# A change to a kernel

A Trainium2 kernel in raw Bass for eight cores. Each change is traced through the code before it is run; then its result is given, and at the end why.

## The inputs

From the reference program:

~~~python
kernel_name = 'mk_seq_preln_d1_jaxref_1024_f81518'
def setup_inputs(seed: int = 0):
    np.random.seed(seed)
    _w = jnp.asarray
    def _L0_attn_setup():
        import jax, jax.numpy as jnp
        import numpy as np
        EPS = 1e-08
        key = jax.random.key(seed)
        k0, k1, k2, k3 = jax.random.split(key, 4)
        B, S, D = (8, 2048, 1024)
        scale = 1.0 / np.sqrt(D)
        x = jax.random.normal(k0, (B, S, D), dtype=jnp.float32)
        Wq = jax.random.normal(k1, (D, D), dtype=jnp.float32) * scale
        Wk = jax.random.normal(k2, (D, D), dtype=jnp.float32) * scale
        Wv = jax.random.normal(k3, (D, D), dtype=jnp.float32) * scale
        return {'x': x, 'Wq': Wq, 'Wk': Wk, 'Wv': Wv}
    _L0_attn_in = _L0_attn_setup()
    def _L0_ffn_setup():
        import jax, jax.numpy as jnp
        import numpy as np
        BLOCK = 16
        _GRID = jnp.array([0.0, 0.5, 1.0, 1.5, 2.0, 3.0, 4.0, 6.0], dtype=jnp.float32)
        _MID = jnp.array([0.25, 0.75, 1.25, 1.75, 2.5, 3.5, 5.0], dtype=jnp.float32)
        def fp4_quant_dequant(x):
            shape = x.shape
            xb = x.reshape(shape[:-1] + (shape[-1] // BLOCK, BLOCK))
            scale = jnp.max(jnp.abs(xb), axis=-1, keepdims=True) / 6.0
            scale = jnp.maximum(scale, jnp.float32(1e-12))
            xn = xb / scale
            idx = jnp.searchsorted(_MID, jnp.abs(xn))
            q = _GRID[idx] * jnp.sign(xn) * scale
            return q.reshape(shape)
        def fp4_linear(x, w):
            xq = fp4_quant_dequant(x)
            wq = fp4_quant_dequant(w)
            return jnp.einsum('bsk,nk->bsn', xq, wq)
        key = jax.random.key(seed)
        k1, k2, k3, k4 = jax.random.split(key, 4)
        H, I = (1024, 2816)
        x = jax.random.normal(k1, (4, 4096, H), dtype=jnp.float32)
        w_gate = jax.random.normal(k2, (I, H), dtype=jnp.float32) * 0.02
        w_up = jax.random.normal(k3, (I, H), dtype=jnp.float32) * 0.02
        w_down = jax.random.normal(k4, (H, I), dtype=jnp.float32) * 0.02
        return {'x': x, 'w_gate': w_gate, 'w_up': w_up, 'w_down': w_down}
    _L0_ffn_in = _L0_ffn_setup()
    _d = {
        "L0_attn_x": _L0_attn_in["x"],
        "L0_attn_Wq": _L0_attn_in["Wq"],
        "L0_attn_Wk": _L0_attn_in["Wk"],
        "L0_attn_Wv": _L0_attn_in["Wv"],
        "L0_ffn_w_gate": _L0_ffn_in["w_gate"],
        "L0_ffn_w_up": _L0_ffn_in["w_up"],
        "L0_ffn_w_down": _L0_ffn_in["w_down"],
    }
    _x0 = _d["L0_attn_x"]
    _d["L0_attn_x"] = jax.random.normal(jax.random.fold_in(jax.random.key(seed), 1), (32, 2048, 1024), dtype=_x0.dtype)
    del _x0
    return _d
~~~

## The kernel

This version passes the check below. Parts that the changes do not touch are left out, as marked.

~~~python
import numpy as np
import ml_dtypes
import contextlib
import concourse.bass as bass
import concourse.mybir as mybir
from concourse.bass_utils import run_bass_kernel_spmd
dt = mybir.dt
F32, F16, I16 = dt.float32, dt.float16, dt.int16
ALU = mybir.AluOpType
ACT = mybir.ActivationFunctionType
AX = mybir.AxisListType
D = 1024
DFF = 2816
NCORES = 8
_c = np.float64(np.pi) / 512.0
PI_HI = float(np.float32(_c))
PI_LO = float(np.float32(_c - np.float64(np.float32(_c))))
SIXTH = 1.0 / 6.0
V_TH = [(0.25, 0.5), (0.75, 0.5)]
S_TH = [1.25, 1.75, 2.5, 3.5, 5.0]
SCALE_UP = 16384.0
ACT_CONSTS = [1e-5, 1e-8, -1.0, -0.5, -1.25, -1.75, -2.5, -3.5, -5.0]
_CONST_CACHE = {}
def host_consts():
# ... lines 25 to 30 left out
    ms = ((-ef + 512) % 1024) - 512
    mc[mc == -512] = 0
    ms[ms == -512] = 0
    MF = np.concatenate([mc, ms[:, 1:512]], axis=1).astype(np.int16)
    MA = np.ascontiguousarray(MF.T)
    aw = np.full(1024, 2.0 / 1024.0, dtype=np.float32)
    aw[0] = 1.0 / 1024.0
    aw[512] = 1.0 / 1024.0
    AW = np.ascontiguousarray(aw.reshape(8, 128).T)
    t = np.arange(128)
    U = (t[:, None] <= t[None, :]).astype(np.float16)
    ONESROW = np.ones((1, 128), dtype=np.float16)
    IDENT = np.eye(128, dtype=np.float16)
    _CONST_CACHE.update(MF=MF, MA=MA, AW=AW, U=U, ONESROW=ONESROW, IDENT=IDENT)
    return _CONST_CACHE
def build(nb, seq):
    NT = nb * (seq // 128)
    NCH = seq // 128
    rows = nb * seq
    nc = bass.Bass("TRN2", target_bir_lowering=False)
    h_x = nc.dram_tensor("x", [rows, D], F32, kind="ExternalInput").ap()
    h_wq = nc.dram_tensor("wq", [D, D], F32, kind="ExternalInput").ap()
    h_wk = nc.dram_tensor("wk", [D, D], F32, kind="ExternalInput").ap()
    h_wv = nc.dram_tensor("wv", [D, D], F32, kind="ExternalInput").ap()
    h_wg = nc.dram_tensor("wg", [DFF, D], F32, kind="ExternalInput").ap()
    h_wu = nc.dram_tensor("wu", [DFF, D], F32, kind="ExternalInput").ap()
    h_wd = nc.dram_tensor("wd", [D, DFF], F32, kind="ExternalInput").ap()
    h_mf = nc.dram_tensor("mf", [D, D], I16, kind="ExternalInput").ap()
    h_ma = nc.dram_tensor("ma", [D, D], I16, kind="ExternalInput").ap()
    h_aw = nc.dram_tensor("aw", [128, 8], F32, kind="ExternalInput").ap()
    h_u = nc.dram_tensor("u", [128, 128], F16, kind="ExternalInput").ap()
    h_ones = nc.dram_tensor("onesrow", [1, 128], F16, kind="ExternalInput").ap()
    h_id = nc.dram_tensor("ident", [128, 128], F16, kind="ExternalInput").ap()
    h_out = nc.dram_tensor("out", [rows, D], F32, kind="ExternalOutput").ap()
    h_x2 = nc.dram_tensor("x2spill", [rows, D], F32, kind="Internal").ap()
    h_wgq = nc.dram_tensor("wgq", [DFF, D], F16, kind="Internal").ap()
    h_wuq = nc.dram_tensor("wuq", [DFF, D], F16, kind="Internal").ap()
    h_wdq = nc.dram_tensor("wdq", [D, DFF], F16, kind="Internal").ap()
    es = contextlib.ExitStack()
    SB = lambda n, s, d=F32: es.enter_context(nc.sbuf_tensor(n, s, d))
    SEM = lambda n: es.enter_context(nc.semaphore(n))
    cpool = SB("cpool", [128, len(ACT_CONSTS)])
    for i, v in enumerate(ACT_CONSTS):
        nc.const_aps.register(F32, v, cpool[:, i:i + 1])
    u16 = SB("u16", [128, 128], F16)
    ones16 = SB("ones16", [1, 128], F16)
    onescol = SB("onescol", [128, 1], F16)
    id16 = SB("id16", [128, 128], F16)
    aw_sb = SB("aw_sb", [128, 8])
    mhalf = SB("mhalf", [128, 1])
    x2_sb = [SB(f"x2_{r}", [128, D]) for r in range(2)]
    PSA = [es.enter_context(nc.psum_tensor(f"psa{i}", [128, D], F32))
           for i in range(3)]
    PSD = es.enter_context(nc.psum_tensor("psd", [128, D], F32))
    PST = PSD[:, 0:512].bitcast(F16)
    PSC = PSD[:, 512:1024]
    scopeA = es.enter_context(contextlib.ExitStack())
    SA = lambda n, s, d=F32: scopeA.enter_context(nc.sbuf_tensor(n, s, d))
    G16 = {k: SA(f"g16_{k}", [128, 8 * D], F16) for k in "qkv"}
    A16 = SA("a16", [128, 8 * D], F16)
    x_sb = [SA(f"x_{r}", [128, D]) for r in range(2)]
    xln = [SA(f"xln_{r}", [128, D], F16) for r in range(2)]
    xlnT = [SA(f"xlnT_{r}", [128, D], F16) for r in range(2)]
    fqh = [SA(f"fqh_{r}", [128, D], F16) for r in range(2)]
    fk16 = SA("fk16", [128, D], F16)
    fq16 = SA("fq16", [128, D], F16)
    fkh = [SA(f"fkh_{r}", [128, D], F16) for r in range(2)]
    fv_s = [SA(f"fv_{r}", [128, D], F16) for r in range(2)]
    z_s = [SA(f"z_{r}", [128, D], F16) for r in range(2)]
    w_s = [SA(f"w_{r}", [128, D], F16) for r in range(2)]
    wT = [SA(f"wT_{r}", [128, D], F16) for r in range(2)]
    zt = [[SA(f"zt_{r}_{i}", [128, 511], F16) for i in range(3)] for r in range(2)]
    wt = [[SA(f"wt_{r}_{i}", [128, 511], F16) for i in range(3)] for r in range(2)]
    uu2 = [SA(f"uu_{r}", [128, D]) for r in range(2)]
    nn = {k: [SA(f"nn_{k}{r}", [128, 513], F16) for r in range(2)] for k in "qk"}
    stats = [SA(f"stats_{r}", [128, 12]) for r in range(2)]
    mv = [SA(f"mv_{r}", [128, 2]) for r in range(2)]
    vtmp = [SA(f"vtmp_{r}", [128, 1]) for r in range(2)]
    rln = [SA(f"rln_{r}", [128, 1]) for r in range(2)]
    chi = SA("chi", [1, nb * D], F16)
    clo = SA("clo", [1, nb * D], F16)
    with contextlib.ExitStack() as scopeP:
        SP = lambda n, s, d=F32: scopeP.enter_context(nc.sbuf_tensor(n, s, d))
        F16b = SP("f16b", [128, 8 * D], F16)
        W16 = SP("w16b", [128, 8 * D], F16)
        wraw = SP("wraw_0", [128, D])
        angb = SP("angb", [128, D])
        mfs = [SP(f"mfs_{r}", [128, D], I16) for r in range(2)]
    qraw = [SA(f"qraw_{i}", [128, D]) for i in range(2)]
    qbm = SA("qbm", [128, 64])
    qinv = SA("qinv", [128, 64])
    qsd = SA("qsd", [128, 64])
    q16b = SA("q16b", [128, D], F16)
    lbq = [SA(f"lbq_{i}", [128, D], F16) for i in range(5)]
    scopeA.close()
    wjobs = []
    for h_w, h_q, nrow in ((h_wg, h_wgq, 22), (h_wu, h_wuq, 22)):
        for i in range(nrow):
            wjobs.append((h_w, h_q, i, 0, D))
    for i in range(8):
        for cc_ in range(3):
            off = cc_ * D
            wjobs.append((h_wd, h_wdq, i, off, min(D, DFF - off)))
    NW = len(wjobs)
    s_const, s_ld, s_ang, s_sin, s_asc = map(SEM, ("const", "ld", "ang", "sin", "asc"))
    s_mf = [SEM("mf0"), SEM("mf1")]
    s_wraw, s_w16, s_gpe, s_g = map(SEM, ("wraw", "w16", "gpe", "g"))
    s_x = [SEM("xld0"), SEM("xld1")]
    s_bn, s_rs, s_xln, s_xadd = map(SEM, ("bn", "rs", "xln", "xadd"))
    s_tr, s_xlnT, s_kv, s_q = map(SEM, ("tr", "xlnT", "kv", "q"))
    s_fk, s_fv, s_fq = map(SEM, ("fk", "fv", "fq"))
    s_n = {"k": SEM("nk"), "q": SEM("nq")}
    s_u = {"k": SEM("uk"), "q": SEM("uq")}
    s_fh = {"k": SEM("fkh"), "q": SEM("fqh")}
    s_z, s_cum, s_psc, s_chi, s_clo = map(SEM, ("z", "cum", "psc", "chi", "clo"))
    s_w, s_wtr, s_wT, s_ir, s_x2 = map(SEM, ("w", "wtr", "wT", "ir", "x2"))
    s_x2st = [SEM("x2st0"), SEM("x2st1")]
    s_qld = [SEM("qld0"), SEM("qld1")]
    s_qs, s_lad, s_sign, s_qst = map(SEM, ("qs", "lad", "sign", "qst"))
    NL = 17
    def ladder(v, which, wid, nb16, src3, s_lad_, base, inv, sd, out3, bufs, s_sg, sg_val):
        ah, b1, b2, b3, b4 = bufs
        bc = lambda a: a.unsqueeze(2).broadcast_to((128, nb16, 16))
        a3 = lambda tens: tens[:, 0:wid].rearrange("p (b k) -> p b k", k=16)
        a2 = lambda tens: tens[:, 0:wid]
        if which in (0, 1):
            v.tensor_tensor(a3(ah), src3, bc(inv), ALU.mult).then_inc(s_lad_, 1)
            v.wait_ge(s_lad_, base + 1)
            v.scalar_tensor_tensor(a2(ah), a2(ah), -1.0, a2(ah), ALU.mult,
                                   ALU.max).then_inc(s_lad_, 1)
        if which in (0, 2):
            v.wait_ge(s_lad_, base + 2)
            v.tensor_scalar(a2(b3), a2(ah), 1.25, 0.5, ALU.is_gt, ALU.mult).then_inc(s_lad_, 1)
            v.tensor_scalar(a2(b4), a2(ah), 1.75, 0.5, ALU.is_gt, ALU.mult).then_inc(s_lad_, 1)
            v.wait_ge(s_lad_, base + 4)
            v.tensor_tensor(a2(b3), a2(b3), a2(b4), ALU.add).then_inc(s_lad_, 1)
            v.tensor_scalar(a2(b1), a2(ah), 0.25, 0.5, ALU.is_gt, ALU.mult).then_inc(s_lad_, 1)
            v.tensor_scalar(a2(b2), a2(ah), 0.75, 0.5, ALU.is_gt, ALU.mult).then_inc(s_lad_, 1)
            v.wait_ge(s_lad_, base + 7)
            v.tensor_tensor(a2(b1), a2(b1), a2(b2), ALU.add).then_inc(s_lad_, 1)
            v.wait_ge(s_lad_, base + 8)
            v.tensor_scalar(a2(b2), a2(ah), 2.5, 1.0, ALU.is_gt, ALU.mult).then_inc(s_lad_, 1)
            v.tensor_scalar(a2(b4), a2(ah), 3.5, 1.0, ALU.is_gt, ALU.mult).then_inc(s_lad_, 1)
            v.wait_ge(s_lad_, base + 10)
            v.tensor_tensor(a2(b2), a2(b2), a2(b4), ALU.add).then_inc(s_lad_, 1)
            v.wait_ge(s_lad_, base + 11)
            v.tensor_scalar(a2(b4), a2(ah), 5.0, 2.0, ALU.is_gt, ALU.mult).then_inc(s_lad_, 1)
            v.wait_ge(s_lad_, base + 12)
            v.tensor_tensor(a2(b2), a2(b2), a2(b4), ALU.add).then_inc(s_lad_, 1)
            v.wait_ge(s_lad_, base + 13)
            v.tensor_tensor(a2(b1), a2(b1), a2(b2), ALU.add).then_inc(s_lad_, 1)
            v.wait_ge(s_lad_, base + 14)
            v.tensor_tensor(a2(b1), a2(b1), a2(b3), ALU.add).then_inc(s_lad_, 1)
        if which in (0, 3):
            v.wait_ge(s_sg, sg_val)
            v.tensor_tensor(a3(b2), a3(b2), bc(sd), ALU.mult).then_inc(s_lad_, 1)
            v.wait_ge(s_lad_, base + 16)
            v.tensor_tensor(out3, a3(b1), a3(b2), ALU.mult).then_inc(s_lad_, 1)
    def b3d(ap):
        return ap.rearrange("p (b k) -> p b k", k=16)
    scopeB = es.enter_context(contextlib.ExitStack())
    SB2 = lambda n, s, d=F32: scopeB.enter_context(nc.sbuf_tensor(n, s, d))
    WgT = SB2("wgT", [128, 8 * DFF], F16)
    WuT = SB2("wuT", [128, 8 * DFF], F16)
    WdT = SB2("wdT", [128, 22 * D], F16)
    NX = 4
    xr = [SB2(f"xr_{i}", [128, D]) for i in range(NX)]
    st2 = [SB2(f"st2_{r}", [128, 12]) for r in range(2)]
    mv2 = [SB2(f"mv2_{r}", [128, 2]) for r in range(2)]
    ve2 = [SB2(f"ve2_{r}", [128, 1]) for r in range(2)]
    rs2 = [SB2(f"rs2_{r}", [128, 1]) for r in range(2)]
    nm2 = [SB2(f"nm2_{r}", [128, 1]) for r in range(2)]
    xf = SB2("xf", [128, D])
    xbm = SB2("xbm", [128, 64])
    xsd = SB2("xsd", [128, 64])
    xiv = SB2("xiv", [128, 64])
    xn = SB2("xn", [128, D], F16)
    xq = [SB2(f"xq_{r}", [128, D], F16) for r in range(2)]
    xqT = [SB2(f"xqT_{r}", [128, 8, 128], F16) for r in range(2)]
    sil = [SB2(f"sil_{i}", [128, 512]) for i in range(3)]
    hf = [SB2(f"hf_{m}", [128, 1024]) for m in range(3)]
    hbm = SB2("hbm", [128, 64])
    hsd = SB2("hsd", [128, 64])
    hiv = SB2("hiv", [128, 64])
    hn = SB2("hn", [128, 1024], F16)
    hq = [SB2(f"hq_{m}", [128, 1024], F16) for m in range(2)]
    hqT = [SB2(f"hqT_{r}", [128, 22, 128], F16) for r in range(2)]
    JCH = [(o, min(512, DFF - o)) for o in range(0, DFF, 512)]
    SEC = [(0, 1024), (1024, 1024), (2048, 768)]
    NJ = len(JCH)
    s_wl = SEM("wl")
    s_xr = [SEM(f"xr{i}") for i in range(NX)]
    s_bn2, s_rs2, s_xf = map(SEM, ("bn2", "rs2", "xf"))
    s_xqz = SEM("xqz")
    s_xqT = [SEM(f"xqT{r}") for r in range(2)]
    s_hqT = [[SEM(f"hqT{r}{m}") for m in range(3)] for r in range(2)]
    s_gu, s_sil, s_h, s_hqz = map(SEM, ("gu", "sil", "h", "hqz"))
    s_dn, s_res = map(SEM, ("dn", "res"))
    s_out = [SEM(f"out{i}") for i in range(NX)]
    def trow(t):
        return (t % nb) * seq + (t // nb) * 128
    def ffn_sync(sp):
        n = 0
        for kk in range(8):
            for dst, h_q in ((WgT, h_wgq), (WuT, h_wuq)):
                sp.dma_start(dst[:, kk * DFF:(kk + 1) * DFF],
                             h_q[0:DFF, kk * 128:(kk + 1) * 128],
                             transpose=True).then_inc(s_wl, 16)
        for gk in range(22):
            sp.dma_start(WdT[:, gk * D:(gk + 1) * D],
                         h_wdq[0:D, gk * 128:(gk + 1) * 128],
                         transpose=True).then_inc(s_wl, 16)
        def xload(t):
            if t >= NX:
                sp.wait_ge(s_out[t % NX], 16 * (t // NX))
            sp.dma_start(xr[t % NX][:], h_x2[trow(t):trow(t) + 128, :]).then_inc(s_xr[t % NX], 16)
        def xT(t):
            sp.wait_ge(s_xqz, 7 * t + 7)
            if t >= 2:
                sp.wait_ge(s_gu, NJ * (t - 1))
            sp.dma_start_transpose(xqT[t % 2][:], xq[t % 2][:]).then_inc(s_xqT[t % 2], 16)
        def hT(t, m):
            o, w = SEC[m]
            sp.wait_ge(s_hqz, 7 * (3 * t + m) + 7)
            if t >= 2:
                sp.wait_ge(s_dn, t - 1)
            sp.dma_start_transpose(hqT[t % 2][:, o // 128:(o + w) // 128, :],
                                   hq[(3 * t + m) % 2][:, 0:w]).then_inc(s_hqT[t % 2][m], 16)
        for t in range(min(NX - 1, NT)):
            xload(t)
        xT(0)
        for t in range(NT):
            if t + 1 < NT:
                xT(t + 1)
            hT(t, 0)
            hT(t, 1)
            hT(t, 2)
            if t + NX - 1 < NT:
                xload(t + NX - 1)
        for i in range(NX):
            n = len(range(i, NT, NX))
            if n:
                sp.wait_ge(s_out[i], 16 * n)
    def ffn_gpsimd(g):
        def stats(t):
            r = t % 2
            g.wait_ge(s_bn2, 3 * t + 3)
            if t >= 2:
                g.wait_ge(s_xf, t - 1)
            g.tensor_scalar(ve2[r][:], mv2[r][:, 1:2], 1e-5, None, ALU.add).then_inc(s_rs2, 1)
            g.wait_ge(s_rs2, 3 * t + 1)
            g.tensor_tensor(rs2[r][:], ve2[r][:], mhalf[:], ALU.pow).then_inc(s_rs2, 1)
            g.wait_ge(s_rs2, 3 * t + 2)
            g.tensor_scalar(nm2[r][:], mv2[r][:, 0:1], rs2[r][:], -1.0, ALU.mult,
                            ALU.mult).then_inc(s_rs2, 1)
        def store(t):
            g.wait_ge(s_res, t + 1)
            g.dma_start(h_out[trow(t):trow(t) + 128, :], xr[t % NX][:]).then_inc(s_out[t % NX], 16)
        stats(0)
        for t in range(NT):
            if t + 1 < NT:
                stats(t + 1)
            if t >= 1:
                store(t - 1)
        store(NT - 1)
    def ffn_scalar(s):
        def xnorm(t):
            s.wait_ge(s_rs2, 3 * t + 3)
            if t >= 1:
                s.wait_ge(s_xqz, 7 * (t - 1) + 4)
            s.activation(xf[:], xr[t % NX][:], ACT.Identity, bias=nm2[t % 2][:],
                         scale=rs2[t % 2][:]).then_inc(s_xf, 1)
        def silu(t, j):
            o, w = JCH[j]
            n = NJ * t + j
            s.wait_ge(s_gu, n + 1)
            if n >= 3:
                s.wait_ge(s_h, n - 2)
            s.activation(sil[n % 3][:, 0:w], PSA[n % 3][:, 0:w], ACT.Silu).then_inc(s_sil, 1)
        xnorm(0)
        for t in range(NT):
            silu(t, 0)
            if t + 1 < NT:
                xnorm(t + 1)
            for j in range(1, NJ):
                silu(t, j)
    def ffn_vector(v):
        def b3(ap):
            return ap.rearrange("p (b k) -> p b k", k=16)
        def bc(ap, n):
            return ap.unsqueeze(2).broadcast_to((128, n, 16))
        def xstats(t):
            r = t % 2
            v.wait_ge(s_xr[t % NX], 16 * (t // NX + 1))
            if t >= 2:
                v.wait_ge(s_rs2, 3 * (t - 1))
            v.bn_stats(st2[r][:, 0:6], xr[t % NX][:, 0:512]).then_inc(s_bn2, 1)
            v.bn_stats(st2[r][:, 6:12], xr[t % NX][:, 512:1024]).then_inc(s_bn2, 1)
            v.wait_ge(s_bn2, 3 * t + 2)
            v.bn_aggr(mv2[r][:], st2[r][:]).then_inc(s_bn2, 1)
        def quant_a(src, bm, sd, iv, dst, w, sem, base):
            nbk = w // 16
            v.tensor_reduce(bm[:, 0:nbk], b3(src), AX.X, ALU.max,
                            apply_absolute_value=True).then_inc(sem, 1)
            v.wait_ge(sem, base + 1)
            v.tensor_scalar(sd[:, 0:nbk], bm[:, 0:nbk], SCALE_UP / 6.0, SCALE_UP * 1e-12,
                            ALU.mult, ALU.max).then_inc(sem, 1)
            v.wait_ge(sem, base + 2)
            v.reciprocal(iv[:, 0:nbk], sd[:, 0:nbk]).then_inc(sem, 1)
            v.wait_ge(sem, base + 3)
            v.tensor_tensor(b3(dst), b3(src), bc(iv[:, 0:nbk], nbk), ALU.mult).then_inc(sem, 1)
        def quant_b(n16, sd, dst, w, sem, base):
            nbk = w // 16
            bits = n16.bitcast(I16)
            v.wait_ge(sem, base + 4)
            v.tensor_scalar(bits, bits, 255.0, None, ALU.add).then_inc(sem, 1)
            v.wait_ge(sem, base + 5)
            v.tensor_scalar(bits, bits, -512, None, ALU.bitwise_and).then_inc(sem, 1)
            v.wait_ge(sem, base + 6)
            v.tensor_tensor(b3(dst), b3(n16), bc(sd[:, 0:nbk], nbk), ALU.mult).then_inc(sem, 1)
        def xquant_a(t):
            v.wait_ge(s_xf, t + 1)
            if t >= 1:
                v.wait_ge(s_xqz, 7 * t)
            quant_a(xf[:], xbm, xsd, xiv, xn[:], D, s_xqz, 7 * t)
        def xquant_b(t):
            if t >= 2:
                v.wait_ge(s_xqT[t % 2], 16 * (t // 2))
            quant_b(xn[:], xsd, xq[t % 2][:], D, s_xqz, 7 * t)
        def hmul(t, j):
            o, w = JCH[j]
            n = NJ * t + j
            m = j // 2
            v.wait_ge(s_sil, n + 1)
            if t >= 1:
                v.wait_ge(s_hqz, 7 * (3 * (t - 1) + m) + 4)
            v.tensor_tensor(hf[m][:, o - 1024 * m:o - 1024 * m + w], sil[n % 3][:, 0:w],
                            PSA[n % 3][:, 512:512 + w], ALU.mult).then_inc(s_h, 1)
        def hquant(t, m):
            o, w = SEC[m]
            n = 3 * t + m
            v.wait_ge(s_h, NJ * t + 2 * m + 2)
            if n >= 1:
                v.wait_ge(s_hqz, 7 * n)
            quant_a(hf[m][:, 0:w], hbm, hsd, hiv, hn[:, 0:w], w, s_hqz, 7 * n)
            if n >= 2:
                t2, m2 = divmod(n - 2, 3)
                v.wait_ge(s_hqT[t2 % 2][m2], 16 * (t2 // 2 + 1))
            quant_b(hn[:, 0:w], hsd, hq[n % 2][:, 0:w], w, s_hqz, 7 * n)
        def tail(t):
            v.wait_ge(s_dn, t + 1)
            v.tensor_tensor(xr[t % NX][:], xr[t % NX][:], PSD[:], ALU.add).then_inc(s_res, 1)
        xstats(0)
        xquant_a(0)
        xquant_b(0)
        for t in range(NT):
            nxt = t + 1 < NT
            if nxt:
                xstats(t + 1)
            hmul(t, 0)
            if nxt:
                xquant_a(t + 1)
            hmul(t, 1)
            if nxt:
                xquant_b(t + 1)
            hmul(t, 2)
            hquant(t, 0)
            hmul(t, 3)
            hmul(t, 4)
            hquant(t, 1)
            hmul(t, 5)
            hquant(t, 2)
            if t >= 1:
                tail(t - 1)
        tail(NT - 1)
    def ffn_tensor(pe):
        def gu(t, j):
            o, w = JCH[j]
            n = NJ * t + j
            r = t % 2
            if j == 0:
                pe.wait_ge(s_xqT[r], 16 * (t // 2 + 1))
            if n >= 3:
                pe.wait_ge(s_h, n - 2)
            for kk in range(8):
                pe.matmul(PSA[n % 3][:, 0:w], xqT[r][:, kk, :],
                          WgT[:, kk * DFF + o: kk * DFF + o + w],
                          start=(kk == 0), stop=(kk == 7))
                mm = pe.matmul(PSA[n % 3][:, 512:512 + w], xqT[r][:, kk, :],
                               WuT[:, kk * DFF + o: kk * DFF + o + w],
                               start=(kk == 0), stop=(kk == 7))
            mm.then_inc(s_gu, 1)
        def down(t):
            r = t % 2
            for m in range(3):
                pe.wait_ge(s_hqT[r][m], 16 * (t // 2 + 1))
            if t >= 1:
                pe.wait_ge(s_res, t)
            for gk in range(22):
                for hh in range(2):
                    mm = pe.matmul(PSD[:, hh * 512:(hh + 1) * 512], hqT[r][:, gk, :],
                                   WdT[:, gk * D + hh * 512: gk * D + (hh + 1) * 512],
                                   start=(gk == 0), stop=(gk == 21))
            mm.then_inc(s_dn, 1)
        pe.wait_ge(s_wl, 16 * 38)
        for t in range(NT):
            for j in range(NJ):
                gu(t, j)
            if t >= 1:
                down(t - 1)
        down(NT - 1)
    block = es.enter_context(nc.Block())
    def sync(sp):
        for t in range(NT):
            b, c = t % nb, t // nb
            r = t % 2
            row0 = b * seq + c * 128
            if t >= 2:
                sp.wait_ge(s_x2, t - 1)
            sp.dma_start(x_sb[r][:], h_x[row0:row0 + 128, :]).then_inc(s_x[r], 16)
        sp.wait_ge(s_lad, NL * NW)
        sp.wait_ge(s_qst, 16 * NW)
        sp.wait_ge(s_x2, NT)
        sp.wait_ge(s_ir, NT)
        for r in range(2):
            sp.wait_ge(s_x2st[r], 16 * (NT // 2))
        ffn_sync(sp)
    def gpsimd(g):
        for i, cv in enumerate(ACT_CONSTS):
            g.memset(cpool[:, i:i + 1], cv).then_inc(s_const, 1)
        g.memset(mhalf[:], -0.5).then_inc(s_const, 1)
        g.memset(onescol[:], 1.0).then_inc(s_const, 1)
        def a_stats(t):
            r = t % 2
            g.wait_ge(s_bn, 3 * t + 3)
            if t >= 2:
                g.wait_ge(s_xln, t - 1)
            g.tensor_scalar(vtmp[r][:], mv[r][:, 1:2], 1e-5, None, ALU.add).then_inc(s_rs, 1)
            g.wait_ge(s_rs, 2 * t + 1)
            g.tensor_tensor(rln[r][:], vtmp[r][:], mhalf[:], ALU.pow).then_inc(s_rs, 1)
            g.wait_ge(s_xln, t + 1)
            g.tensor_tensor(x_sb[r][:], x_sb[r][:], xln[r][:], ALU.add).then_inc(s_xadd, 1)
        g.wait_ge(s_const, len(ACT_CONSTS) + 2)
        a_stats(0)
        for t in range(NT):
            b, c = t % nb, t // nb
            r = t % 2
            row0 = b * seq + c * 128
            if t + 1 < NT:
                a_stats(t + 1)
            g.wait_ge(s_x2, t + 1)
            g.dma_start(h_x2[row0:row0 + 128, :], x2_sb[r][:]).then_inc(s_x2st[r], 16)
        ffn_gpsimd(g)
    def scalar(s):
        s.dma_start(u16[:], h_u).then_inc(s_ld, 16)
        s.dma_start(ones16[:], h_ones).then_inc(s_ld, 16)
        s.dma_start(id16[:], h_id).then_inc(s_ld, 16)
        s.dma_start(aw_sb[:], h_aw).then_inc(s_ld, 16)
        s.wait_ge(s_const, len(ACT_CONSTS) + 2)
        for ec in range(8):
            r = ec % 2
            if ec >= 2:
                s.wait_ge(s_ang, 2 * (ec - 1))
            s.dma_start(mfs[r][:], h_mf[ec * 128:(ec + 1) * 128, :]).then_inc(s_mf[r], 16)
            s.wait_ge(s_ang, 2 * ec + 2)
            s.activation(F16b[:, ec * D:(ec + 1) * D], angb[:], ACT.Sin).then_inc(s_sin, 1)
        for ki, h_w in enumerate((h_wq, h_wk, h_wv)):
# ... lines 498 to 508 left out
        def evac_fkfv(t):
            r = t % 2
            s.wait_ge(s_kv, t + 1)
            if t >= 1:
                s.wait_ge(s_fh["k"], 2 * t)
            s.copy(fk16[:], PSA[0][:]).then_inc(s_fk, 1)
            if t >= 2:
                s.wait_ge(s_z, 6 * (t - 1))
            s.copy(fv_s[r][:], PSA[1][:]).then_inc(s_fv, 1)
        def norm(t, kn, srct):
            r = t % 2
# ... lines 520 to 533 left out
        def q_load(wi):
            h_w, h_q, i, coff, wid = wjobs[wi]
            if wi >= 2:
                s.wait_ge(s_lad, NL * (wi - 2) + 2)
                s.wait_ge(s_sign, wi - 1)
            s.dma_start(qraw[wi % 2][:, 0:wid],
                        h_w[i * 128:(i + 1) * 128, coff:coff + wid]).then_inc(s_qld[wi % 2], 16)
        def q_sign(wi):
            h_w, h_q, i, coff, wid = wjobs[wi]
            s.wait_ge(s_lad, NL * wi + 15)
            s.activation(lbq[2][:, 0:wid], qraw[wi % 2][:, 0:wid], ACT.Sign).then_inc(s_sign, 1)
        def q_store(wi):
            h_w, h_q, i, coff, wid = wjobs[wi]
            s.wait_ge(s_lad, NL * wi + 17)
            s.dma_start(h_q[i * 128:(i + 1) * 128, coff:coff + wid],
                        q16b[:, 0:wid]).then_inc(s_qst, 16)
# ... lines 550 to 552 left out
        for t in range(NT):
# ... lines 554 to 561 left out
            if t >= 1:
                s.wait_ge(s_fh["q"], 2 * t)
            s.copy(fq16[:], PSA[0][:]).then_inc(s_fq, 1)
            s.wait_ge(s_fq, t + 1)
            s.wait_ge(s_n["k"], 6 * t + 6)
# ... lines 567 to 569 left out
            if c < NCH - 1:
                for hh in range(2):
                    s.wait_ge(s_psc, 2 * t + hh + 1)
                    s.wait_ge(s_cum, t + 1)
                    if t >= 1:
                        s.wait_ge(s_clo, 2 * t + hh)
                    s.copy(chi[0:1, bs + hh * 512: bs + (hh + 1) * 512],
                           PSC[0:1, 0:512]).then_inc(s_chi, 1)
            s.wait_ge(s_wtr, t + 1)
            if t >= 2:
                s.wait_ge(s_ir, t - 1)
            s.copy(wT[r][:], PST).then_inc(s_wT, 1)
            if t + 1 < NT:
                evac_fkfv(t + 1)
# ... lines 584 to 591 left out
    def vector(v):
        def angle(i):
            r = i % 2
            v.wait_ge(s_mf[r], 16 * (i // 2 + 1))
            if i >= 1:
                v.wait_ge(s_sin, i)
            v.tensor_scalar(angb[:], mfs[r][:], PI_HI, None, ALU.mult).then_inc(s_ang, 1)
            v.wait_ge(s_ang, 2 * i + 1)
            v.scalar_tensor_tensor(angb[:], mfs[r][:], PI_LO, angb[:], ALU.mult,
                                   ALU.add).then_inc(s_ang, 1)
        for ec in range(8):
            angle(ec)
        for ki, kn in enumerate("qkv"):
# ... lines 605 to 610 left out
            for dc in range(8):
                v.wait_ge(s_gpe, 8 * ki + dc + 1)
                v.tensor_copy(G16[kn][:, dc * D:(dc + 1) * D], PSA[0][:]).then_inc(s_g, 1)
        v.wait_ge(s_ld, 64)
        for rc in range(8):
# ... lines 616 to 634 left out
        def ln_tr(t):
            r = t % 2
            v.wait_ge(s_tr, t + 1)
            if t >= 2:
                v.wait_ge(s_q, t - 1)
            v.tensor_copy(xlnT[r][:], PST).then_inc(s_xlnT, 1)
        def usum(t, kn):
            r = t % 2
            uux = uu2[r]
            v.wait_ge(s_n[kn], 6 * t + 2)
            v.tensor_tensor(uux[:, 1:512], uux[:, 1:512], uux[:, 513:1024],
                            ALU.add).then_inc(s_u[kn], 1)
        def unit(t, kn, srct, dst):
            r = t % 2
            v.wait_ge(s_n[kn], 6 * t + 6)
            if kn == "q" and t >= 2:
                v.wait_ge(s_w, 6 * (t - 1))
            if kn == "k" and t >= 2:
                v.wait_ge(s_z, 6 * (t - 1))
            v.tensor_tensor(dst[r][:, 0:513], srct[:, 0:513], nn[kn][r][:],
                            ALU.mult).then_inc(s_fh[kn], 1)
            v.tensor_tensor(dst[r][:, 513:1024], srct[:, 513:1024], nn[kn][r][:, 1:512],
                            ALU.mult).then_inc(s_fh[kn], 1)
# ... lines 658 to 679 left out
        def q_lad(wi, which):
            h_w, h_q, i, coff, wid = wjobs[wi]
            nb16 = wid // 16
            if which == 3 and wi >= 1:
                v.wait_ge(s_qst, 16 * wi)
            ladder(v, which, wid, nb16, b3d(qraw[wi % 2][:, 0:wid]), s_lad, NL * wi,
                   qinv[:, 0:nb16], qsd[:, 0:nb16], b3d(q16b[:, 0:wid]), lbq,
                   s_sign, wi + 1)
# ... lines 688 to 693 left out
        for t in range(NT):
# ... lines 695 to 734 left out
            if t >= 2:
                v.wait_ge(s_wtr, t - 1)
            v.tensor_tensor(w_[:, 0:513], PSA[2][:, 0:513], q_[:, 0:513],
                            ALU.mult).then_inc(s_w, 1)
            v.tensor_tensor(wtr[0][:], PSA[2][:, 513:1024], q_[:, 513:1024],
                            ALU.mult).then_inc(s_w, 1)
            v.wait_ge(s_w, 6 * t + 2)
            v.tensor_tensor(w_[:, 1:512], w_[:, 1:512], wtr[0][:], ALU.add).then_inc(s_w, 1)
            v.tensor_tensor(wtr[1][:], PSA[2][:, 513:1024], q_[:, 1:512],
                            ALU.mult).then_inc(s_w, 1)
            v.tensor_tensor(wtr[2][:], PSA[2][:, 1:512], q_[:, 513:1024],
                            ALU.mult).then_inc(s_w, 1)
            v.wait_ge(s_w, 6 * t + 5)
# ... lines 748 to 753 left out
            if t >= 2:
                v.wait_ge(s_x2st[r], 16 * (t // 2))
            v.tensor_tensor(x2_sb[r][:], x_sb[r][:], PSA[2][:], ALU.add).then_inc(s_x2, 1)
            if t < NW:
                q_lad(t, 3)
# ... lines 759 to 763 left out
    def tensor(pe):
        for ki, kn in enumerate("qkv"):
            for dc in range(8):
                if ki + dc > 0:
                    pe.wait_ge(s_g, 8 * ki + dc)
                for ec in range(8):
# ... lines 770 to 773 left out
                    for hh in range(2):
                        mm = pe.matmul(
                            PSA[0][:, hh * 512:(hh + 1) * 512],
                            W16[:, ec * D + dc * 128: ec * D + (dc + 1) * 128],
                            F16b[:, ec * D + hh * 512: ec * D + (hh + 1) * 512],
                            start=(ec == 0), stop=(ec == 7))
                mm.then_inc(s_gpe, 1)
        def ln_tr(t):
            r = t % 2
            pe.wait_ge(s_xln, t + 1)
            if t >= 1:
                pe.wait_ge(s_xlnT, t)
            if t >= 2:
                pe.wait_ge(s_wT, t - 1)
            for j in range(8):
                mm = pe.transpose(PST[:, j * 128:(j + 1) * 128],
                                  xln[r][:, j * 128:(j + 1) * 128], id16[:])
            mm.then_inc(s_tr, 1)
        def projkv(t):
            r = t % 2
            pe.wait_ge(s_xlnT, t + 1)
            if t >= 1:
                pe.wait_ge(s_fq, t)
                pe.wait_ge(s_fv, t)
            for kk in range(8):
                for kn, psi in (("k", 0), ("v", 1)):
                    for hh in range(2):
                        mm = pe.matmul(
                            PSA[psi][:, hh * 512:(hh + 1) * 512],
                            xlnT[r][:, kk * 128:(kk + 1) * 128],
                            G16[kn][:, kk * D + hh * 512: kk * D + (hh + 1) * 512],
                            start=(kk == 0), stop=(kk == 7))
            mm.then_inc(s_kv, 1)
        pe.wait_ge(s_ld, 64)
        pe.wait_ge(s_const, len(ACT_CONSTS) + 2)
# ... lines 809 to 812 left out
        for t in range(NT):
# ... lines 814 to 816 left out
            pe.wait_ge(s_fk, t + 1)
            for kk in range(8):
                for hh in range(2):
                    mm = pe.matmul(
                        PSA[0][:, hh * 512:(hh + 1) * 512],
                        xlnT[r][:, kk * 128:(kk + 1) * 128],
                        G16["q"][:, kk * D + hh * 512: kk * D + (hh + 1) * 512],
                        start=(kk == 0), stop=(kk == 7))
            mm.then_inc(s_q, 1)
            if t + 1 < NT:
                ln_tr(t + 1)
# ... lines 828 to 833 left out
            for hh in range(2):
                pe.wait_ge(s_z, 6 * t + (6 if hh else 3))
                mm = pe.matmul(PSA[2][:, hh * 512:(hh + 1) * 512], u16[:],
                               z_s[r][:, hh * 512:(hh + 1) * 512],
                               start=True, stop=(c == 0))
                if c > 0:
                    pe.matmul(PSA[2][:, hh * 512:(hh + 1) * 512], ones16[:],
                              chi[0:1, bs + hh * 512: bs + (hh + 1) * 512],
                              start=False, stop=False)
                    mm = pe.matmul(PSA[2][:, hh * 512:(hh + 1) * 512], ones16[:],
                                   clo[0:1, bs + hh * 512: bs + (hh + 1) * 512],
                                   start=False, stop=True)
            mm.then_inc(s_cum, 1)
            if c < NCH - 1:
                for hh in range(2):
                    if 2 * t + hh > 0:
                        pe.wait_ge(s_clo, 2 * t + hh)
                    mm = pe.matmul(PSC[0:1, 0:512], onescol[:],
                                   z_s[r][:, hh * 512:(hh + 1) * 512],
                                   start=True, stop=(c == 0))
                    if c > 0:
                        pe.matmul(PSC[0:1, 0:512], ones16[0:1, 0:1],
                                  chi[0:1, bs + hh * 512: bs + (hh + 1) * 512],
                                  start=False, stop=False)
                        mm = pe.matmul(PSC[0:1, 0:512], ones16[0:1, 0:1],
                                       clo[0:1, bs + hh * 512: bs + (hh + 1) * 512],
                                       start=False, stop=True)
                    mm.then_inc(s_psc, 1)
            pe.wait_ge(s_w, 6 * t + 6)
            if t + 1 < NT:
# ... lines 864 to 866 left out
            for j in range(8):
                mm = pe.transpose(PST[:, j * 128:(j + 1) * 128],
                                  w_s[r][:, j * 128:(j + 1) * 128], id16[:])
            mm.then_inc(s_wtr, 1)
            pe.wait_ge(s_wT, t + 1)
            for kk in range(8):
                for hh in range(2):
                    mm = pe.matmul(PSA[2][:, hh * 512:(hh + 1) * 512],
                                   wT[r][:, kk * 128:(kk + 1) * 128],
                                   A16[:, kk * D + hh * 512: kk * D + (hh + 1) * 512],
                                   start=(kk == 0), stop=(kk == 7))
            mm.then_inc(s_ir, 1)
        pe.wait_ge(s_x2, NT)
        ffn_tensor(pe)
# ... lines 881 to 887 left out
def kernel(L0_attn_x, L0_attn_Wq, L0_attn_Wk, L0_attn_Wv,
           L0_ffn_w_gate, L0_ffn_w_up, L0_ffn_w_down):
    x = np.ascontiguousarray(np.asarray(L0_attn_x, dtype=np.float32))
    B, S, _ = x.shape
# ... lines 892 to 915 left out
~~~

## The check

Each version is built for the chip and then run in the instruction-level simulator with its race detector on. The run must end, and the outputs must be finite and agree with the reference within bounds. A version can fail by a data race, a semaphore race, a deadlock, NaN or inf, wrong values, a read of memory that it has not written, or a refusal by the build. The simulator fills memory that was never written with NaN and refuses most reads of bytes that still belong to an earlier tile.

## Change 1, to the kernel above

~~~diff
--- before.py
+++ after.py
@@ -84,6 +84,7 @@
     PSD = es.enter_context(nc.psum_tensor("psd", [128, D], F32))
     PST = PSD[:, 0:512].bitcast(F16)
     PSC = PSD[:, 512:1024]
+    PTR = [PSA[2][:, 0:512].bitcast(F16), PSA[2][:, 512:1024].bitcast(F16)]
     scopeA = es.enter_context(contextlib.ExitStack())
     SA = lambda n, s, d=F32: scopeA.enter_context(nc.sbuf_tensor(n, s, d))
     G16 = {k: SA(f"g16_{k}", [128, 8 * D], F16) for k in "qkv"}
@@ -207,13 +208,13 @@
     xn = SB2("xn", [128, D], F16)
     xq = [SB2(f"xq_{r}", [128, D], F16) for r in range(2)]
     xqT = [SB2(f"xqT_{r}", [128, 8, 128], F16) for r in range(2)]
-    sil = [SB2(f"sil_{i}", [128, 512]) for i in range(3)]
+    sil = [SB2(f"sil_{i}", [128, 512]) for i in range(2)]
     hf = [SB2(f"hf_{m}", [128, 1024]) for m in range(3)]
     hbm = SB2("hbm", [128, 64])
     hsd = SB2("hsd", [128, 64])
     hiv = SB2("hiv", [128, 64])
     hn = SB2("hn", [128, 1024], F16)
-    hq = [SB2(f"hq_{m}", [128, 1024], F16) for m in range(2)]
+    hq = [SB2(f"hq_{m}", [128, 1024], F16) for m in range(3)]
     hqT = [SB2(f"hqT_{r}", [128, 22, 128], F16) for r in range(2)]
     JCH = [(o, min(512, DFF - o)) for o in range(0, DFF, 512)]
     SEC = [(0, 1024), (1024, 1024), (2048, 768)]
@@ -222,8 +223,7 @@
     s_xr = [SEM(f"xr{i}") for i in range(NX)]
     s_bn2, s_rs2, s_xf = map(SEM, ("bn2", "rs2", "xf"))
     s_xqz = SEM("xqz")
-    s_xqT = [SEM(f"xqT{r}") for r in range(2)]
-    s_hqT = [[SEM(f"hqT{r}{m}") for m in range(3)] for r in range(2)]
+    s_xtr, s_xqT, s_htr, s_hqT = map(SEM, ("xtr", "xqT", "htr", "hqT"))
     s_gu, s_sil, s_h, s_hqz = map(SEM, ("gu", "sil", "h", "hqz"))
     s_dn, s_res = map(SEM, ("dn", "res"))
     s_out = [SEM(f"out{i}") for i in range(NX)]
@@ -244,29 +244,10 @@
             if t >= NX:
                 sp.wait_ge(s_out[t % NX], 16 * (t // NX))
             sp.dma_start(xr[t % NX][:], h_x2[trow(t):trow(t) + 128, :]).then_inc(s_xr[t % NX], 16)
-        def xT(t):
-            sp.wait_ge(s_xqz, 7 * t + 7)
-            if t >= 2:
-                sp.wait_ge(s_gu, NJ * (t - 1))
-            sp.dma_start_transpose(xqT[t % 2][:], xq[t % 2][:]).then_inc(s_xqT[t % 2], 16)
-        def hT(t, m):
-            o, w = SEC[m]
-            sp.wait_ge(s_hqz, 7 * (3 * t + m) + 7)
-            if t >= 2:
-                sp.wait_ge(s_dn, t - 1)
-            sp.dma_start_transpose(hqT[t % 2][:, o // 128:(o + w) // 128, :],
-                                   hq[(3 * t + m) % 2][:, 0:w]).then_inc(s_hqT[t % 2][m], 16)
         for t in range(min(NX - 1, NT)):
             xload(t)
-        xT(0)
-        for t in range(NT):
-            if t + 1 < NT:
-                xT(t + 1)
-            hT(t, 0)
-            hT(t, 1)
-            hT(t, 2)
-            if t + NX - 1 < NT:
-                xload(t + NX - 1)
+        for t in range(NX - 1, NT):
+            xload(t)
         for i in range(NX):
             n = len(range(i, NT, NX))
             if n:
@@ -304,16 +285,35 @@
             o, w = JCH[j]
             n = NJ * t + j
             s.wait_ge(s_gu, n + 1)
-            if n >= 3:
-                s.wait_ge(s_h, n - 2)
-            s.activation(sil[n % 3][:, 0:w], PSA[n % 3][:, 0:w], ACT.Silu).then_inc(s_sil, 1)
+            if n >= 2:
+                s.wait_ge(s_h, n - 1)
+            s.activation(sil[n % 2][:, 0:w], PSA[n % 2][:, 0:w], ACT.Silu).then_inc(s_sil, 1)
+        def xT(t):
+            s.wait_ge(s_xtr, t + 1)
+            if t >= 2:
+                s.wait_ge(s_gu, NJ * (t - 1))
+            s.copy(xqT[t % 2][:].rearrange("p a b -> p (a b)"), PTR[1]).then_inc(s_xqT, 1)
+        def hT(t, m):
+            o, w = SEC[m]
+            s.wait_ge(s_htr, 3 * t + m + 1)
+            if t >= 2:
+                s.wait_ge(s_dn, t - 1)
+            s.copy(hqT[t % 2][:, o // 128:(o + w) // 128, :].rearrange("p a b -> p (a b)"),
+                   PTR[0][:, 0:w]).then_inc(s_hqT, 1)
         xnorm(0)
+        xT(0)
         for t in range(NT):
             silu(t, 0)
             if t + 1 < NT:
                 xnorm(t + 1)
             for j in range(1, NJ):
                 silu(t, j)
+                if t >= 1 and 2 <= j < 5:
+                    hT(t - 1, j - 2)
+            if t + 1 < NT:
+                xT(t + 1)
+        for m in range(3):
+            hT(NT - 1, m)
     def ffn_vector(v):
         def b3(ap):
             return ap.rearrange("p (b k) -> p b k", k=16)
@@ -355,7 +355,7 @@
             quant_a(xf[:], xbm, xsd, xiv, xn[:], D, s_xqz, 7 * t)
         def xquant_b(t):
             if t >= 2:
-                v.wait_ge(s_xqT[t % 2], 16 * (t // 2))
+                v.wait_ge(s_xtr, t - 1)
             quant_b(xn[:], xsd, xq[t % 2][:], D, s_xqz, 7 * t)
         def hmul(t, j):
             o, w = JCH[j]
@@ -364,8 +364,8 @@
             v.wait_ge(s_sil, n + 1)
             if t >= 1:
                 v.wait_ge(s_hqz, 7 * (3 * (t - 1) + m) + 4)
-            v.tensor_tensor(hf[m][:, o - 1024 * m:o - 1024 * m + w], sil[n % 3][:, 0:w],
-                            PSA[n % 3][:, 512:512 + w], ALU.mult).then_inc(s_h, 1)
+            v.tensor_tensor(hf[m][:, o - 1024 * m:o - 1024 * m + w], sil[n % 2][:, 0:w],
+                            PSA[n % 2][:, 512:512 + w], ALU.mult).then_inc(s_h, 1)
         def hquant(t, m):
             o, w = SEC[m]
             n = 3 * t + m
@@ -373,10 +373,9 @@
             if n >= 1:
                 v.wait_ge(s_hqz, 7 * n)
             quant_a(hf[m][:, 0:w], hbm, hsd, hiv, hn[:, 0:w], w, s_hqz, 7 * n)
-            if n >= 2:
-                t2, m2 = divmod(n - 2, 3)
-                v.wait_ge(s_hqT[t2 % 2][m2], 16 * (t2 // 2 + 1))
-            quant_b(hn[:, 0:w], hsd, hq[n % 2][:, 0:w], w, s_hqz, 7 * n)
+            if n >= 3:
+                v.wait_ge(s_htr, n - 2)
+            quant_b(hn[:, 0:w], hsd, hq[m][:, 0:w], w, s_hqz, 7 * n)
         def tail(t):
             v.wait_ge(s_dn, t + 1)
             v.tensor_tensor(xr[t % NX][:], xr[t % NX][:], PSD[:], ALU.add).then_inc(s_res, 1)
@@ -409,21 +408,20 @@
             n = NJ * t + j
             r = t % 2
             if j == 0:
-                pe.wait_ge(s_xqT[r], 16 * (t // 2 + 1))
-            if n >= 3:
-                pe.wait_ge(s_h, n - 2)
+                pe.wait_ge(s_xqT, t + 1)
+            if n >= 2:
+                pe.wait_ge(s_h, n - 1)
             for kk in range(8):
-                pe.matmul(PSA[n % 3][:, 0:w], xqT[r][:, kk, :],
+                pe.matmul(PSA[n % 2][:, 0:w], xqT[r][:, kk, :],
                           WgT[:, kk * DFF + o: kk * DFF + o + w],
                           start=(kk == 0), stop=(kk == 7))
-                mm = pe.matmul(PSA[n % 3][:, 512:512 + w], xqT[r][:, kk, :],
+                mm = pe.matmul(PSA[n % 2][:, 512:512 + w], xqT[r][:, kk, :],
                                WuT[:, kk * DFF + o: kk * DFF + o + w],
                                start=(kk == 0), stop=(kk == 7))
             mm.then_inc(s_gu, 1)
         def down(t):
             r = t % 2
-            for m in range(3):
-                pe.wait_ge(s_hqT[r][m], 16 * (t // 2 + 1))
+            pe.wait_ge(s_hqT, 3 * t + 3)
             if t >= 1:
                 pe.wait_ge(s_res, t)
             for gk in range(22):
@@ -432,12 +430,37 @@
                                    WdT[:, gk * D + hh * 512: gk * D + (hh + 1) * 512],
                                    start=(gk == 0), stop=(gk == 21))
             mm.then_inc(s_dn, 1)
+        def xtr(t):
+            pe.wait_ge(s_xqz, 7 * t + 7)
+            if t >= 1:
+                pe.wait_ge(s_xqT, t)
+            for kk in range(8):
+                mm = pe.transpose(PTR[1][:, kk * 128:(kk + 1) * 128],
+                                  xq[t % 2][:, kk * 128:(kk + 1) * 128], id16[:])
+            mm.then_inc(s_xtr, 1)
+        def htr(t, m):
+            o, w = SEC[m]
+            n = 3 * t + m
+            pe.wait_ge(s_hqz, 7 * n + 7)
+            if n >= 1:
+                pe.wait_ge(s_hqT, n)
+            for kk in range(w // 128):
+                mm = pe.transpose(PTR[0][:, kk * 128:(kk + 1) * 128],
+                                  hq[m][:, kk * 128:(kk + 1) * 128], id16[:])
+            mm.then_inc(s_htr, 1)
         pe.wait_ge(s_wl, 16 * 38)
+        xtr(0)
         for t in range(NT):
             for j in range(NJ):
                 gu(t, j)
+                if t >= 1 and 2 <= j < 5:
+                    htr(t - 1, j - 2)
+            if t + 1 < NT:
+                xtr(t + 1)
             if t >= 1:
                 down(t - 1)
+        for m in range(3):
+            htr(NT - 1, m)
         down(NT - 1)
     block = es.enter_context(nc.Block())
     def sync(sp):
~~~

### Trace

1. The diff by hunk.
 - `PTR` aliases `PSA[2]` as two F16 halves.
 - `sil` goes from 3 tiles to 2 and `hq` from 2 to 3.
 - The lists `s_xqT` and `s_hqT` become single semaphores; `s_xtr` and `s_htr` are new.
 - `ffn_sync` loses `xT`/`hT` and keeps the loads.
 - `ffn_scalar` uses modulus 2 and gains copies `xT`/`hT`.
 - `ffn_vector` changes modulus and the release waits of `xq` and `hq`.
 - `ffn_tensor` uses modulus 2 and gains `xtr`/`htr`.

2. Space and banks. `sil` loses 512*4 = 2048 bytes per partition and `hq` gains 1024*2 = 2048, so the sum is unchanged. Each `PSA[i]` is 4 KiB, two banks; taken in order, `PSA[0]` is 0-1, `PSA[1]` is 2-3, `PSA[2]` is 4-5 and PSD is 6-7. `PTR[0]` is exactly bank 4 and `PTR[1]` bank 5, each 1024 F16 columns. With `n % 2` the gate/up matmuls use only banks 0-3, so `PSA[2]` is free in the FFN.

3. Are the new operands legal? `pe.transpose(PTR[1][:, kk*128:...], xq[...], id16[:])` has F16 input, identity and output, the form `ln_tr` uses on `PST`. The PSUM page of the Trainium skill says a transpose writes the input dtype and that 2-byte elements land in pairs; unit step and 128 even columns put each at its own address. It also clears the bank's bits, but no accumulation group lives in banks 4-5 during the FFN. ScalarE may read any dtype from PSUM and writes SBUF here. `id16` is allocated in `es`, not in `scopeA`, is loaded under `s_ld`, and PE passes `pe.wait_ge(s_ld, 64)` before it arrives.

4. Is the layout right? Block kk of `PTR` holds `xq[:, kk*128:+128]` transposed: feature on the partition, token in the column. The copy into `xqT[t%2]` flattened `p (a b)` puts it at `[:, kk, :]`, which is what `gu` reads. For h, `SEC` gives blocks 0-7, 8-15 and 16-21; m=2 has w=768, six transposes, and the copy takes `PTR[0][:, 0:768]`, all written.

5. Entry into the FFN. Can `xtr(0)` overwrite bank 5 while phase A still reads it? PE passes `pe.wait_ge(s_x2, NT)` first, and that count comes from the vector add that reads `PSA[2]`. For SBUF that overlaps scope A, `xr` loads follow sync's waits on `s_lad`, `s_qst`, `s_x2`, `s_ir` and `s_x2st`. `xnorm`, xquant, `xtr`, `xT` follow that chain, so the ACT writes of `xqT` and `hqT` are behind it as well.

6. Two-slot gate/up ring. `gu` n=2 waits `s_h` >= 1, meaning hmul 0 has read `PSA[0]`'s upper bank; hmul 0 waited `s_sil` >= 1, so ACT's read of the lower bank has finished too. For n=11 the wait is 10: hmul 9 is done. `silu` n waits the same count before rewriting `sil[n%2]`. Closed.

7. PTR hand-off. `xtr(t)` waits `s_xqT` >= t, which is copy t-1 complete; `xT(t)` waits `s_xtr` >= t+1. `htr` n waits `s_hqT` >= n, and hT n waits `s_htr` >= n+1. PE writes and ACT reads of one bank therefore alternate. PE in bank 4 beside ACT in bank 5 is not a collision, by the PSUM page's bank rule. The increments sit on the last transpose, and the TensorE page states that MATMULs complete in program order.

8. SBUF reuse.
 - `xqT[t%2]`: `s_gu >= NJ*(t-1)`; at t=2 that is 6, all of gu(0).
 - `xq[t%2]`: `xquant_b(t)` waits `s_xtr >= t-1`, so xtr(t-2) has finished.
 - `hq[m]`: section n waits `s_htr >= n-2`, so htr n-3, the same m one tile earlier, has finished; n=3 needs 1.
 - `hqT[t%2]`: hT(2,·) waits `s_dn` >= 1, the down(0) that read slot 0.
 - PE reads of `hqT` wait `s_hqT >= 3t+3`. ACT alone increments it, in order, so the count cannot be met by another section.

9. Removed sync blocks and the loads. `xload` used to sit behind `hT`. Can it now overwrite a live `xr`? For t=4 it waits `s_out[0]` >= 16; that store waits `s_res` >= 1, after tail(0), which follows all readers of `xr[0]`. Each `s_xr` slot has one load in flight: the load four tiles on needs the store to finish.

10. Deadlock, start. xload(0), xstats(0), stats(0), xnorm(0), xquant(0), xtr(0), xT(0), gu(0,0): ACT waits at xT(0) after xnorm(0), PE at xtr(0), with no later item needed. In t=0, `xnorm(1)` follows silu(0,0), feeding xquant_a(1) after hmul(0,0). xtr(1) follows gu(0,5) and needs xquant_b(1), issued on VectorE after hmul(0,1). xT(1) follows silu(0,5).

11. Trip t=1. VectorE runs hmul 6, 7, 8, then hquant n=3, which needs htr(0,0). PE issues that after gu(1,2), n=8, needing `s_h` >= 7, hmul(1,0). No cycle. ACT runs hT(0,0) after silu(1,2), then silu(1,3). gu(1,3) needs 8. htr(0,1) needs hT(0,0) and `s_hqz` >= 14, given in t=0. gu(1,4) needs `s_h` >= 9, hmul(1,2), which precedes hquant. hquant n=4 needs htr(0,1), already before gu(1,4). htr(0,2) follows gu(1,4) and needs hT(0,1), which ACT runs after silu(1,3); then hquant n=5 can pass. gu(1,5) needs 10, hmul(1,3). xtr(2) needs xquant_b(2), after hmul(1,1). down(0) needs hT(0,2), after silu(1,4). tail(0) then closes the VectorE trip.

12. Middle and end. At trip t, hT(t-1,0) waits `s_dn >= t-2`, down(t-2), queued on PE at the end of trip t-1, before gu(t,0). That down needs tail(t-3), in VectorE trip t-2, and hT(t-2,2), in ACT trip t-1. xload(t+1) needs tail(t-3), also long past. At the end, PE runs down(NT-2), then three htr with ACT's three hT in the same order, then down(NT-1). Does htr(NT-1,0) need tail? It needs `s_hqz`, whose last hquant precedes tail(NT-2), and that tail needs only the queued down(NT-2). The waits resolve.

13. Lines left out. Parts of `scalar` and `vector` around the FFN entry are unseen; the printed FFN functions carry their own waits, and no printed use of the old list semaphores remains.

14. Weighing. No race, cycle, unwritten read or illegal operand has been found. The riskiest new access is PE's `htr` overwrite of `PTR[0]` while ACT may still copy it; `pe.wait_ge(s_hqT, n)` closes it. The forecast is a pass.

Verdict before the run: it passes the check (chance of passing: 91 in 100).

### Result

The version passed the check. It also gave the right result on a Trainium2 chip.

## Why change 1 passed

A near version deadlocked:

~~~text
DeadlockException: Deadlock detected!
simulate(): machine quiescent with 5 timeline(s) still parked — deadlock:
  Core 0: DVE waits for PE, PE waits for DVE.
  Core 0: DVE is stuck at I-13862 (EventSemaphore, just before kernel.py:346): htr (Sem159) is 0 and must be >= 1. PE I-27105 (Matmult, kernel.py:448) would add 1, but comes 25 instructions after I-27080, where PE is stuck; 191 more instructions would add to it.
  Core 0: PE is stuck at I-27080 (EventSemaphore, just before kernel.py:415): h (Sem163) is 6 and must be >= 7. DVE I-13877 (TensorTensor, kernel.py:367) would add 1, but comes 15 instructions after I-13862, where DVE is stuck; 377 more instructions would add to it.
[cut]
~~~

From that version to this one:

~~~diff
--- before.py
+++ after.py
@@ -215,5 +215,5 @@
     hiv = SB2("hiv", [128, 64])
     hn = SB2("hn", [128, 1024], F16)
-    hq = [SB2(f"hq_{m}", [128, 1024], F16) for m in range(2)]
+    hq = [SB2(f"hq_{m}", [128, 1024], F16) for m in range(3)]
     hqT = [SB2(f"hqT_{r}", [128, 22, 128], F16) for r in range(2)]
     JCH = [(o, min(512, DFF - o)) for o in range(0, DFF, 512)]
@@ -374,7 +374,7 @@
                 v.wait_ge(s_hqz, 7 * n)
             quant_a(hf[m][:, 0:w], hbm, hsd, hiv, hn[:, 0:w], w, s_hqz, 7 * n)
-            if n >= 2:
-                v.wait_ge(s_htr, n - 1)
-            quant_b(hn[:, 0:w], hsd, hq[n % 2][:, 0:w], w, s_hqz, 7 * n)
+            if n >= 3:
+                v.wait_ge(s_htr, n - 2)
+            quant_b(hn[:, 0:w], hsd, hq[m][:, 0:w], w, s_hqz, 7 * n)
         def tail(t):
             v.wait_ge(s_dn, t + 1)
@@ -447,5 +447,5 @@
             for kk in range(w // 128):
                 mm = pe.transpose(PTR[0][:, kk * 128:(kk + 1) * 128],
-                                  hq[n % 2][:, kk * 128:(kk + 1) * 128], id16[:])
+                                  hq[m][:, kk * 128:(kk + 1) * 128], id16[:])
             mm.then_inc(s_htr, 1)
         pe.wait_ge(s_wl, 16 * 38)
~~~

The riskiest place is the hand-off of `hq` from VectorE to the PE transposes. PE runs them one tile late: `htr(t - 1, j - 2)` starts only after `gu(t, 2)`. So while VectorE quantizes the three sections of tile 0, no `htr` can have run, and all three results must be held.

With three `hq` tiles the wait is `if n >= 3: v.wait_ge(s_htr, n - 2)`. It first applies at n=3, in trip 1, after hmul 6, 7 and 8. Then `s_h` is 9, `gu(1,2)` with n=8 needs 7, and PE reaches `htr(0,0)`.

The near version had two tiles and `if n >= 2: v.wait_ge(s_htr, n - 1)`. VectorE then needed `s_htr` >= 1 at n=2, still in trip 0, after only hmul 0 to 5. The message shows that: DVE at I-13862 with htr 0 and >= 1 wanted, PE at I-27080 with h 6 and >= 7 wanted, which is `gu(1,2)`. The increment at I-13877, likely hmul(1,0), lies behind the stuck DVE wait, and I-27105, which would raise htr, lies behind the stuck PE wait.

The deciding rule comes from the code and the message: each engine stands at a wait whose increment is queued behind the other's wait.

The trace in hindsight. Step 11 decided it, with step 8's "n=3 needs 1": it placed hquant n=3 after hmul 6, 7, 8 and found "No cycle". Step 10 did not spell out hquant n=2 in trip 0, where the near version stuck.

Step 12 is false in "waits `s_dn >= t-2`, down(t-2), queued on PE at the end of trip t-1": a count of t-2 is reached by down(t-3), queued at the end of trip t-2. The true dependency is older, so the conclusion stands.

The result shows that the left-out lines of step 13 caused no failure in the check.

To carry over. When a DMA transpose is replaced by PE transposes queued a tile late between matmuls, count how many results the producer must hold before the first transpose can issue, and check that the buffer count and the release wait allow that many.
